# A change to a kernel

A Trainium2 kernel in raw Bass. Each change is traced through the code before it is run; then its result is given, and at the end why.

## The inputs

From the reference program:

~~~python
kernel_name = 'mk_conv_seq_d4_conv_nchw512_r4_ee6c19'
~~~

The reference program's inputs, by name, type and shape:

~~~text
x: float32 [16, 128, 32, 32]
L0_conv_qkv_w: float32 [384, 128]
L0_conv_qkv_b: float32 [384]
L0_conv_proj_w: float32 [128, 128]
L0_conv_proj_b: float32 [128]
L1_conv_s_B: float32 [4, 128, 32, 32]
L2_conv_pre_g: float32 [128]
L2_conv_pre_b: float32 [128]
L2_conv_norm_g: float32 [128]
L2_conv_norm_b: float32 [128]
L2_conv_post_g: float32 [128]
L2_conv_post_b: float32 [128]
L2_conv_pos_emb: float32 [1, 128, 32, 32]
L2_conv_wq: float32 [128, 128]
L2_conv_wk: float32 [128, 128]
L2_conv_wv: float32 [128, 128]
L2_conv_wq0: float32 [64, 128]
L2_conv_wq1: float32 [64, 128]
L2_conv_wk0: float32 [64, 128]
L2_conv_wk1: float32 [64, 128]
L2_conv_wv0: float32 [64, 128]
L2_conv_wv1: float32 [64, 128]
L2_conv_sa_w1: float32 [16, 128, 1, 1]
L2_conv_sa_b1: float32 [16]
L2_conv_sa_w2: float32 [16, 16, 3, 3]
L2_conv_sa_b2: float32 [16]
L2_conv_sa_w3: float32 [1, 16, 1, 1]
L2_conv_sa_b3: float32 [1]
L2_conv_ff_w1: float32 [128, 256]
L2_conv_ff_b1: float32 [128]
L2_conv_ff_w2: float32 [128, 128]
L2_conv_ff_b2: float32 [128]
L2_conv_out_w: float32 [128, 128]
L2_conv_out_b: float32 [128]
L3_conv_Wq: float32 [16, 128]
L3_conv_bq: float32 [16]
L3_conv_Wk: float32 [16, 128]
L3_conv_bk: float32 [16]
L3_conv_Wv: float32 [128, 128]
L3_conv_bv: float32 [128]
L3_conv_gamma: float32 [1]
~~~

## The kernel

This version passes the check below. Parts that the changes do not touch are left out, as marked.

~~~python
from contextlib import ExitStack
import numpy as np
import concourse.bass as bass
from concourse import mybir
F32 = mybir.dt.float32
ACT, ALU, AX = mybir.ActivationFunctionType, mybir.AluOpType, mybir.AxisListType
P = 128
NB = 16
SIDE = 32
N = SIDE * SIDE
KC = N // P
HEADS, HD = 8, P // 8
STYLES = 4
CG = 16
EPS_COV, EPS_GN = 0.01, 1e-6
ROOT_STEPS = 24
class Batch:
    def __init__(self, k, p):
        self.k, self.p = k, p
    def plus(self, n):
        return Batch(self.k, self.p + n)
    def times(self, n, c=0):
        return self.k * (2 * n) + (n * self.p + c)
    def pairs(self, n):
        return self.k * n + (self.p // 2 + 1) * n
    @property
    def parity(self):
        return self.p % 2
    def index(self):
        return (self.k * 2 + self.p) % NB
F16 = mybir.dt.float16
PRODUCTS = [(0, 0), (0, 1), (1, 0)]
REACH = 2.0 ** 15.9
STEP = 2.0 ** 15
LEAST = 1e-30
class Heads:
    def __init__(self, kind, n, first):
        self.kind, self.n, self.first = kind, n, first
        self.width = 32 if kind == "S" else 64
        self.twos = n // 2
SLOTS = 16
LEAD = 3
def timetable(groups):
    n_g = len(groups)
    size = SLOTS * n_g
    mixed = any(g.kind == "D" for g in groups)
    at = []
    add = lambda time, *step: at.append((time, len(at), step))
    SCORE, VALUES, PIECE, EVAC, SCORE2, MAXIMA, MAXIMA2 = 0.05, 0.2, 0.7, 0.38, 0.45, 0.6, 0.8
    begin = 1 if mixed else -5
    for b in range(NB):
        start = b * size
        ahead = start - size
        piece = lambda slot, *step: add(slot + PIECE, *step)
        add(ahead - size + begin + 12.5 if mixed else ahead - size + 4.5, "load", b)
        if b == 0 or not mixed:
            add(ahead + begin - 4 + 0.9, "reach", b)
            piece(ahead + begin - 3, "bound", b)
            add(ahead + begin - 3 + 0.71, "ratio", b)
            add(ahead + begin - 1.5, "scales", b)
        for i in range(4):
            piece(ahead + begin + i, "qk", b, i // 2, i % 2)
        add(ahead + begin + 3.95, "split", b)
        add(ahead + begin + 6.5, "stackstore", b)
        for i in range(6):
            add(ahead + begin + 8.5 + i, "stackload", b, i)
        for i in range(2):
            piece(ahead + (begin + 4 if mixed else 2) + i, "v", b, i)
        if mixed:
            for i in range(2):
                piece(ahead + begin + 6 + i, "vd", b, i)
            for i in range(4):
                piece(ahead + begin + 8 + i, "dqk", b, i // 2, i % 2)
            add(ahead + begin + 12, "dsplit", b)
        for g, group in enumerate(groups):
            first = start + SLOTS * g
            maxima = first - SLOTS - LEAD
            for i in range(16):
                if group.kind == "S":
                    for half, when in ((0, MAXIMA), (1, MAXIMA2)):
                        add(maxima + i + when, "pair", b, g, i // 8, i % 8, half)
                else:
                    add(maxima + i + MAXIMA, "pair", b, g, 0, i // 2, i % 2)
            add(first - LEAD - 1 + 0.95, "lowest", b, g)
            add(first - LEAD + 0.70, "turn", b, g)
            for half in range(2):
                for kc in range(KC):
                    slot = first + KC * half + kc
                    add(slot + SCORE, "score", b, g, half, kc, 0)
                    if group.kind == "S":
                        add(slot + SCORE2, "score", b, g, half, kc, 1)
                    else:
                        add(slot + SCORE + 0.01, "esum", b, g, half, kc)
                    add(slot + 2 + VALUES, "pv", b, g, half, kc)
                add(first + KC * (half + 1) + 1 + EVAC, "evac", b, g, half)
            done = first + SLOTS + 2
            if group.kind == "D":
                piece(done + 2, "dsum", b, g)
                done += 3
            add(done, "sums", b, g)
            add(done + 1.5, "recip", b, g)
            add(done + 1.9, "invstore", b, g)
            add(done + 3.2, "wide", b, g)
            add(done + 4.7, "norm", b, g)
        done = start + size + (13 if mixed else 9)
        for i in range(4):
            piece(done + i, "proj", b, i)
        add(done + 3.9, "store", b)
        add(done + 3.9, "residual", b + 1)
    return [step for _, _, step in sorted(at)]
def numbered(steps, **uses):
    n, out = 0, {}
    for step in steps:
        if step[0] in uses:
            n += uses[step[0]]
            out[step] = n
    return out
def attend(nc, tag, groups, shared, W, x_in, xe_in, res_in, out, scratch, scale_s, scale_d, bias, most, final):
    zero, ident, ones = (shared[n] for n in ("zero", "ident", "ones"))
    n_g = len(groups)
    mixed = any(g.kind == "D" for g in groups)
    d_g = next((g for g, x in enumerate(groups) if x.kind == "D"), None)
    s_heads = sum(g.n for g in groups if g.kind == "S")
    steps = timetable(groups)
    st_n = numbered(steps, qk=1, dqk=1, score=2)
    mr_n = numbered(steps, bound=1, v=1, vd=1, pair=1, turn=1, dsum=1, proj=1)
    pv_n = numbered(steps, pv=1)
    evac_n = numbered(steps, evac=1)
    esum_n = numbered(steps, esum=1)
    wide_n = {}
    wides = 0
    for b in range(NB):
        for g, group in enumerate(groups):
            wides += 64
            wide_n[b, g] = wides
    with ExitStack() as ctx:
        sb = lambda name, shape, dt=F32: ctx.enter_context(nc.sbuf_tensor(f"{tag}_{name}", shape, dt))
        sem = lambda name: nc.alloc_semaphore(f"{tag}_{name}")
        pairs = shared["bank_pairs"]
        mr = [pairs[0], pairs[1]]
        st = [pairs[2][:, 0, :], pairs[2][:, 1, :], pairs[3][:, 0, :]]
        po = pairs[3][:, 1, :]
        flat = lambda t: t.rearrange("p a b -> p (a b)")
        xin = sb("xin", [P, N])
        xe = sb("xe", [P, N]) if mixed else xin
        qkf = sb("qkf", [P, 2, N])
        parts = [sb(f"parts{w}", [P, 2, N], F16) for w in range(2)]
        stack = [[sb(f"stack{w}{p}", [P, s_heads // 2, N], F16) for p in range(2)] for w in range(2)]
        vs = [sb(f"vs{p}", [P, KC, s_heads, 32]) for p in range(2)]
        e = [sb(f"e{i}", [P, 4, 512]) for i in range(4)]
        osb = [[sb(f"osb{p}{g}", [P, N]) for g in range(n_g)] for p in range(2)]
        mx = [sb(f"mx{p}", [P, 2, 2, KC, 2]) for p in range(2)]
        negm = [sb(f"negm{p}", [P, P]) for p in range(2)]
        top, low = sb("top", [P, P], F16), sb("low", [P, P], F16)
# ... lines 155 to 158 left out
        res = sb("res", [P, N]) if res_in is not None else None
        n_w = 4 if mixed else 2
        largest, nothing = sb("largest", [P, n_w]), sb("nothing", [P, n_w])
        xm, wr = sb("xm", [P, 2]), sb("wr", [P, n_w])
# ... lines 163 to 166 left out
        shift = [sb(f"shift{p}", [P, 2]) for p in range(2)]
        if mixed:
            dqf = sb("dqf", [P, 2, N])
            dparts = [[sb(f"dparts{w}{p}", [P, 2, N], F16) for p in range(2)] for w in range(2)]
            vd = [sb(f"vd{p}", [P, KC, P]) for p in range(2)]
            dmax = sb("dmax", [P, N], F16)
            sel = sb("sel", [P, P], F16)
            esum = [sb(f"esum{half}", [P, N])[:, :] for half in range(2)]
            dsum = sb("dsum", [P, 512])
        const_ready, weighed = sem("const_ready"), sem("weighed")
        x_loaded, res_loaded = sem("x_loaded"), sem("res_loaded")
# ... lines 178 to 186 left out
        block = ctx.enter_context(nc.Block())
        n_loads = 2 if mixed else 1
        n_s = 1 + mixed
        set_of = lambda b: 0 if most is not None else b
        half_of = lambda t, half: t[:, 512 * half:512 * half + 512]
        number = lambda b, g: b * n_g + g
        quad = lambda b, g, half, kc: SLOTS * number(b, g) + KC * half + kc
        bank_of = lambda n: st[(n - 1) % 3]
        slot_of = lambda n: mr[(n - 1) % 2]
        smax_n = lambda b, g: 64 * (number(b, g) + 1)
        last_score = lambda b, g: st_n["score", b, g, 1, KC - 1, groups[g].twos - 1]
        exp_of = lambda b, g, half, kc: st_n["score", b, g, half, kc, groups[g].twos - 1]
        last_max = lambda b, g: mr_n["pair", b, g, groups[g].twos - 1, KC - 1, 1]
        @block.sync
        def _(sp):
            if res is not None:
                sp.dma_start(res[:, :], res_in[0]).then_inc(res_loaded, 16)
            for step in steps:
                kind, b = step[:2]
                p = b % 2
                if kind == "load":
                    if b:
                        sp.wait_ge(mr_full, max(mr_n[kind, b - 1, 1] for kind in (("v", "vd") if mixed else ("v",))))
                        sp.wait_ge(st_full, max(st_n[kind, b - 1, 1, 1] for kind in (("qk", "dqk") if mixed else ("qk",))))
                    sp.dma_start(xin[:, :], x_in[b]).then_inc(x_loaded, 16)
                    if mixed:
                        sp.dma_start(xe[:, :], xe_in[b]).then_inc(x_loaded, 16)
                if kind == "residual" and res is not None and b < NB:
                    sp.wait_ge(mr_free, mr_n["proj", b - 1, 3])
                    sp.dma_start(res[:, :], res_in[b]).then_inc(res_loaded, 16)
                if kind == "stackstore":
                    if b:
                        sp.wait_ge(stack_ready, 192 * b)
                    for w in range(2):
                        sp.wait_ge(q_split, 2 * b + w + 1)
                        sp.dma_start(scratch["halves"][w].rearrange("t p n -> p t n"), parts[w][:, :, :]).then_inc(parts_stored, 16)
                if kind == "stackload":
                    w, t = step[2] // 3, step[2] % 3
                    if step[2] == 0:
# ... lines 226 to 228 left out
                        if b > 1:
                            s_last = max(g for g in range(n_g) if groups[g].kind == "S")
                            sp.wait_ge(st_full, last_score(b - 2, s_last))
                    src = scratch["halves"][w][PRODUCTS[t][w]].rearrange("(i two d) n -> two d i n", two=2, d=HD)
                    for h in range(2):
                        at = 64 * h + 16 * t
                        sp.dma_start(stack[w][p][at:at + 16, :, :], src[h]).then_inc(stack_ready, 16)
                if kind == "turn":
                    g = step[2]
                    sp.wait_ge(mr_free, mr_n[step])
                    if groups[g].kind == "S":
                        first, twos = groups[g].first // 2, groups[g].twos
                        for h in range(2):
                            for row, part in ((64 * h + 48, top), (64 * h + 49, low)):
                                sp.dma_start(stack[0][p][row:row + 1, first:first + twos, :],
                                             part[2 * KC * h:2 * KC * h + 2 * KC, :]).then_inc(smax_ready, 16)
                    else:
# ... lines 246 to 250 left out
                if kind == "sums":
# ... lines 252 to 255 left out
                    if groups[g].kind == "S":
                        sp.wait_ge(evacuated, evac_n["evac", b, g, 1])
                        sp.dma_start(sums_t[j % 2][:, :], osb[p][g][16:P:32, :]).then_inc(sums_in, 16)
                    else:
                        sp.wait_ge(mr_free, mr_n["dsum", b, g])
                        sp.dma_start(sums_t[j % 2][:, 0:16], dsum[0:P:32, :]).then_inc(sums_in, 16)
                if kind == "invstore":
                    g = step[2]
# ... lines 264 to 270 left out
                if kind == "wide":
# ... lines 272 to 282 left out
                    else:
                        for half in range(2):
                            for h in range(n):
                                src = scratch["inverse"][j % 2][half:half + 1, 512 * h:512 * h + 512].to_broadcast([rows, 512])
                                sp.dma_start(wide[width * h:width * h + rows, 512 * half:512 * half + 512], src).then_inc(wide_ready, 16)
                if kind == "store":
                    sp.wait_ge(mr_free, mr_n["proj", b, 3])
                    sp.dma_start(out[b], y[:, :]).then_inc(stored, 16)
            sp.wait_ge(stored, 16 * NB)
        @block.gpsimd
        def _(pool):
            nought = zero[:, 0:1].to_broadcast([P, N])
            def halves_of(src, dst, step, at, done):
                nc.gpsimd.tensor_tensor(dst[:, 0, :], src, nought, ALU.add).then_inc(step, 1)
                pool.wait_ge(step, at)
                nc.gpsimd.tensor_tensor(dst[:, 1, :], src, dst[:, 0, :], ALU.subtract).then_inc(done, 1)
            pool.wait_ge(weighed, 6)
            for step in steps:
                kind, b = step[:2]
                p = b % 2
                if kind == "ratio":
                    pool.wait_ge(mr_free, mr_n["bound", b])
                    nc.gpsimd.tensor_tensor(parted[:, 0:n_s], reach[:, 1:1 + n_s], over[:, 0:n_w:3], ALU.mult).then_inc(ratio_step, 1)
                    pool.wait_ge(ratio_step, 2 * b + 1)
# ... lines 307 to 309 left out
                if kind == "scales":
                    pool.wait_ge(factored, 2 * b + 2)
                    for w in range(2):
                        if "qk" in bias:
                            mm = nc.gpsimd.tensor_tensor(shift[b % 2][:, w:w + 1], bias["qk"][w], factor[b % 2][:, w, 0:1], ALU.mult)
                        else:
                            mm = nc.gpsimd.tensor_tensor(shift[b % 2][:, w:w + 1], zero, zero, ALU.add)
                    mm.then_inc(scaled, 1)
                if kind == "split":
                    for w in range(2):
                        pool.wait_ge(st_free, st_n["qk", b, w, 1])
                        if b:
                            pool.wait_ge(parts_stored, 32 * b)
                        halves_of(qkf[:, w, :], parts[w], split_step, 2 * b + w + 1, q_split)
                if kind == "dsplit":
                    for w in range(2):
                        pool.wait_ge(st_free, st_n["dqk", b, w, 1])
                        if b > 1:
                            pool.wait_ge(st_full, last_score(b - 2, d_g))
                        halves_of(dqf[:, w, :], dparts[w][p], dsplit_step, 2 * b + w + 1, d_split)
                if kind == "esum":
                    g, half, kc = step[2:]
                    src, dst = flat(e[quad(b, g, half, kc) % 4][:, 0:2, :]), esum[half]
                    pool.wait_ge(st_free, exp_of(b, g, half, kc))
                    if kc == 0:
                        if b:
                            pool.wait_ge(mr_full, mr_n["dsum", b - 1, g])
                        nc.gpsimd.tensor_tensor(dst, src, nought, ALU.add).then_inc(esum_done, 1)
                    else:
                        pool.wait_ge(esum_done, esum_n[step] - 1)
                        nc.gpsimd.tensor_tensor(dst, src, dst, ALU.add).then_inc(esum_done, 1)
                if kind == "norm":
# ... lines 342 to 344 left out
                    if groups[g].kind == "D":
                        pool.wait_ge(evacuated, evac_n["evac", b, g, 1])
                    nc.gpsimd.tensor_tensor(osb[p][g][:, :], osb[p][g][:, :], wide[:, :], ALU.mult).then_inc(norm_done, 1)
        @block.tensor
        def _(pe):
            pe.wait_ge(const_ready, 7 + 2 * mixed)
            for step in steps:
                kind, b = step[:2]
# ... lines 353 to 358 left out
                if step in st_n:
                    n = st_n[step]
                    if n > 3:
                        pe.wait_ge(st_free, n - 3)
                if kind == "bound":
                    pe.wait_ge(wr_ready, b + 1)
                    nc.tensor.matmul(slot[:, 0, 0:n_w], ones[:, :], wr[:, :], start=True, stop=True).then_inc(mr_full, 1)
                if kind == "qk":
                    w, half = step[2:]
                    if (w, half) == (0, 0):
                        pe.wait_ge(x_loaded, 16 * n_loads * (b + 1))
                    nc.tensor.matmul(bank_of(n), W["qk"][w], half_of(xin, half), start=True, stop=True).then_inc(st_full, 1)
                if kind == "dqk":
                    w, half = step[2:]
                    nc.tensor.matmul(bank_of(n), W["dqk"][w], half_of(xe if w == 0 else xin, half), start=True, stop=True).then_inc(st_full, 1)
                if kind in ("v", "vd"):
                    for c in range(4):
                        at = P * (4 * step[2] + c)
                        mm = nc.tensor.matmul(slot[:, 0, P * c:P * c + P], xin[:, at:at + P], W[kind], start=True, stop=True)
                    mm.then_inc(mr_full, 1)
                if kind == "pair":
                    g, i, qc, half = step[2:]
                    queries, keys = slice(P * qc, P * qc + P), slice(512 * half, 512 * half + 512)
                    if groups[g].kind == "S":
                        if (i, qc, half) == (0, 0, 0):
                            pe.wait_ge(stack_ready, 192 * (b + 1))
                        two = groups[g].first // 2 + i
                        for h in range(2):
                            rows = slice(64 * h, 64 * h + 48)
# ... lines 388 to 397 left out
                    mm.then_inc(mr_full, 1)
                if kind == "turn":
                    g = step[2]
                    pe.wait_ge(neg_ready, number(b, g) + 1)
                    nc.tensor.transpose(slot[:, 0, 0:P], negm[number(b, g) % 2][:, :], ident[:, :]).then_inc(mr_full, 1)
                if kind == "score":
                    g, half, kc, i = step[2:]
                    keys, queries = slice(P * kc, P * kc + P), slice(512 * half, 512 * half + 512)
                    if (half, kc, i) == (0, 0, 0):
                        pe.wait_ge(smax_ready, smax_n(b, g))
                    if groups[g].kind == "S":
                        two = groups[g].first // 2 + i
                        for h in range(2):
                            rows = slice(64 * h, 64 * h + 50)
                            nc.tensor.matmul(bank_of(n - 1 + h), stack[1][p][rows, two, keys], stack[0][p][rows, two, queries],
                                             start=True, stop=True).then_inc(st_full, 1)
                    else:
# ... lines 415 to 419 left out
                        for h in range(2):
                            rows = slice(64 * h, 64 * h + 64)
                            nc.tensor.matmul(bank_of(n - 1 + h), sel[rows, :], dmax[rows, queries],
                                             start=False, stop=True).then_inc(st_full, 1)
                if kind == "pv":
                    g, half, kc = step[2:]
                    width = groups[g].width
                    if kc == 0:
                        if half == 0:
                            pe.wait_ge(mr_free, mr_n["v" if width == 32 else "vd", b, 1])
                        k = evac_n["evac", b, g, half]
                        if k > 1:
                            pe.wait_ge(evacuated, k - 1)
                    pe.wait_ge(st_free, exp_of(b, g, half, kc))
                    src = e[quad(b, g, half, kc) % 4]
                    for h in range(groups[g].n):
                        v = vs[p][:, kc, groups[g].first + h, :] if width == 32 else vd[p][:, kc, 64 * h:64 * h + 64]
                        mm = nc.tensor.matmul(po[width * h:width * h + width, :], v, src[:, h, :], start=(kc == 0), stop=(kc == KC - 1),
                                              skip_group_check=True, tile_position=(0, width * h))
                    mm.then_inc(pv_done, 1)
                if kind == "dsum":
                    g = step[2]
                    pe.wait_ge(esum_done, esum_n["esum", b, g, 1, KC - 1])
                    for i in range(4):
                        mm = nc.tensor.matmul(slot[32 * i:32 * i + 32, 0, :], ones[:, 0:32], half_of(esum[i // 2], i % 2), start=True, stop=True,
                                              skip_group_check=True, tile_position=(0, 32 * i))
                    mm.then_inc(mr_full, 1)
                if kind == "proj":
                    cut = slice(256 * step[2], 256 * step[2] + 256)
                    pe.wait_ge(norm_done, n_g * (b + 1))
                    for g in range(n_g):
                        mm = nc.tensor.matmul(slot[:, 0, 0:256], W["proj"][g], osb[p][g][:, cut], start=(g == 0), stop=(g == n_g - 1))
                    mm.then_inc(mr_full, 1)
        @block.scalar
        def _(act):
            for step in steps:
                kind, b = step[:2]
                p = b % 2
                if kind == "qk":
                    w, half = step[2:]
                    n = st_n[step]
# ... lines 461 to 465 left out
                    nc.scalar.activation(qkf[:, w, 512 * half:512 * half + 512], bank_of(n), ACT.Identity, bias=shift[set_of(b) % 2][:, w:w + 1],
                                         scale=factor[set_of(b) % 2][:, w, 0:1]).then_inc(st_free, 1)
                if kind == "dqk":
                    w, half = step[2:]
                    n = st_n[step]
# ... lines 471 to 473 left out
                    nc.scalar.activation(dqf[:, w, 512 * half:512 * half + 512], bank_of(n), ACT.Identity,
                                         scale=factor[set_of(b) % 2][:, w, 1:2]).then_inc(st_free, 1)
                if kind == "score":
                    g, half, kc, i = step[2:]
                    n = st_n[step]
                    q = quad(b, g, half, kc)
                    if q >= 4 and i == 0:
                        was = q - 4
                        ob, og, oh, ok = was // SLOTS // n_g, was // SLOTS % n_g, was % SLOTS // KC, was % KC
                        act.wait_ge(pv_done, pv_n["pv", ob, og, oh, ok])
                        if groups[og].kind == "D":
                            act.wait_ge(esum_done, esum_n["esum", ob, og, oh, ok])
                    for h in range(2):
                        act.wait_ge(st_full, n - 1 + h)
                        nc.scalar.activation(e[q % 4][:, 2 * i + h, :], bank_of(n - 1 + h), ACT.Exp).then_inc(st_free, 1)
                if kind == "evac":
                    g, half = step[2:]
                    if b > 1:
                        act.wait_ge(mr_full, mr_n["proj", b - 2, 3])
                    act.wait_ge(pv_done, pv_n["pv", b, g, half, KC - 1])
                    nc.scalar.activation(half_of(osb[p][g], half), po, ACT.Copy).then_inc(evacuated, 1)
        @block.vector
        def _(dve):
# ... lines 497 to 502 left out
            nc.vector.memset(wide[:, :], 0.0).then_inc(const_ready, 1)
            if mixed:
                nc.vector.memset(dmax[:, :], 0.0).then_inc(const_ready, 1)
                nc.vector.memset(sel[:, :], 0.0).then_inc(const_ready, 1)
            nc.vector.memset(power[:, :], 0.5).then_inc(weighed, 1)
            nc.vector.memset(rescale[:, 0:1], scale_s).then_inc(weighed, 1)
            nc.vector.memset(rescale[:, 1:2], scale_d).then_inc(weighed, 1)
            weights = W["qk"] + ([W["dqk"][1], W["dqk"][0]] if mixed else [])
            for i, w in enumerate(weights):
                mm = nc.vector.tensor_reduce(largest[:, i:i + 1], w, AX.X, ALU.max, apply_absolute_value=True)
            mm.then_inc(weighed, 1)
            if "qk" in bias:
                for w in range(2):
                    mm = nc.vector.tensor_reduce(nothing[:, w:w + 1], bias["qk"][w], AX.X, ALU.max, apply_absolute_value=True)
                mm.then_inc(weighed, 1)
            else:
# ... lines 519 to 521 left out
            dve.wait_ge(weighed, 6)
            dve.wait_ge(const_ready, 5 + 2 * mixed)
            for p in range(2):
                nc.vector.memset(vs[p][:, :, :, 16:17], 1.0).then_inc(const_ready, 1)
            if mixed:
                for h in range(2):
                    nc.vector.memset(sel[64 * h:64 * h + 2, :], STEP)
            for step in steps:
# ... lines 530 to 534 left out
                if kind == "reach":
                    if b:
                        dve.wait_ge(mr_full, mr_n["bound", b - 1])
                    if most is None:
                        dve.wait_ge(x_loaded, 16 * n_loads * (b + 1))
                        nc.vector.tensor_reduce(xm[:, 0:1], xin[:, :], AX.X, ALU.max, apply_absolute_value=True).then_inc(xm_ready, 1)
                        dve.wait_ge(xm_ready, b + 1)
                    for w in range(n_w):
# ... lines 543 to 546 left out
                if kind == "scales":
                    if b > 1:
                        dve.wait_ge(st_free, st_n["qk", b - 2, 1, 1])
                    dve.wait_ge(balanced, b + 1)
                    nc.vector.reciprocal(turned[:, 0:n_s], balance[:, 0:n_s]).then_inc(turn_step, 1)
# ... lines 552 to 556 left out
                    nc.vector.scalar_tensor_tensor(out=factor[b % 2][:, 1, 0:n_s], in0=over[:, 1:1 + n_s], scalar=REACH, in1=turned[:, 0:n_s],
                                                   op0=ALU.mult, op1=ALU.min).then_inc(factored, 1)
                if kind == "bound":
                    if b:
                        dve.wait_ge(scaled, b)
                    dve.wait_ge(mr_full, n)
                    nc.vector.reciprocal(over[:, :], slot[:, 0, 0:n_w])
                    nc.vector.tensor_copy(reach[:, :], slot[:, 0, 0:n_w]).then_inc(mr_free, 1)
                if kind in ("v", "vd"):
                    blocks = slice(4 * step[2], 4 * step[2] + 4)
                    if b > 1:
                        dve.wait_ge(pv_done, pv_n["pv", b - 2, n_g - 1, 1, KC - 1])
                    dve.wait_ge(mr_full, n)
                    if kind == "v":
                        nc.vector.tensor_copy(vs[p][:, blocks, :, 0:16],
                                              slot[:, 0, :].rearrange("p (c h d) -> p c h d", c=4, d=HD)).then_inc(mr_free, 1)
                    else:
                        nc.vector.tensor_copy(vd[p][:, blocks, :], slot[:, 0, :].rearrange("p (c m) -> p c m", c=4)).then_inc(mr_free, 1)
                if kind == "pair":
                    g, i, qc, half = step[2:]
# ... lines 577 to 579 left out
                    dve.wait_ge(mr_full, n)
                    nc.vector.tensor_reduce(mx[j % 2][:, :, i, qc, half], slot[:, :, :], AX.X, ALU.max).then_inc(mr_free, 1)
                if kind == "lowest":
                    g = step[2]
                    j = number(b, g)
                    dve.wait_ge(mr_free, last_max(b, g))
                    if j > 1:
                        dve.wait_ge(mr_free, mr_n["turn", (j - 2) // n_g, (j - 2) % n_g])
                    twos = groups[g].twos
                    nc.vector.tensor_reduce(negm[j % 2][:, 0:2 * twos * KC].rearrange("p (h i c) -> p h i c", h=2, c=KC), mx[j % 2][:, :, 0:twos, :, :],
                                            AX.X, ALU.max, negate=True).then_inc(neg_ready, 1)
                if kind == "turn":
                    g = step[2]
                    j = number(b, g)
# ... lines 594 to 599 left out
                    nc.vector.scalar_tensor_tensor(out=low[0:rows, :], in0=slot[0:rows, 0, 0:P], scalar=1.0 / STEP, in1=top[0:rows, :],
                                                   op0=ALU.mult, op1=ALU.subtract).then_inc(mr_free, 1)
                if kind == "dsum":
                    if b:
                        dve.wait_ge(sums_in, 16 * (number(b - 1, g) + 1))
                    dve.wait_ge(mr_full, n)
                    nc.vector.tensor_copy(dsum[:, :], slot[:, 0, :]).then_inc(mr_free, 1)
                if kind == "recip":
                    g = step[2]
# ... lines 609 to 613 left out
                    nc.vector.reciprocal(inverse[j % 2][:, 0:cols], sums_t[j % 2][:, 0:cols]).then_inc(inverse_ready, 1)
                if kind == "proj":
                    cut = slice(256 * step[2], 256 * step[2] + 256)
                    if step[2] == 0:
# ... lines 618 to 627 left out
def pipeline(eng, stages, do, images=NB):
    lag = max(x for _, x in stages)
    def turn(k, p):
        for name, late in stages:
            b = Batch(k, p - late)
            if isinstance(k, int) and not 0 <= 2 * k + b.p < images:
                continue
            do(name, b)
    whole = min((lag + 3) // 2 * 2, images)
    for t in range(whole):
        turn(t // 2, t % 2)
    if whole < images:
        with eng.Fori(whole // 2, images // 2) as k:
            turn(k, 0)
            turn(k, 1)
    for t in range(images, images + lag):
        turn(t // 2, t % 2)
def before(b, n=1):
    return not (isinstance(b.k, int) and 2 * b.k + b.p - n < 0)
def statistics(nc, tag, shared, x_in, images, mean, cov):
    with ExitStack() as ctx:
        sb = lambda name, shape: ctx.enter_context(nc.sbuf_tensor(f"{tag}_{name}", shape, F32))
        sem = lambda name: nc.alloc_semaphore(f"{tag}_{name}")
# ... lines 651 to 664 left out
        ident = shared["ident"]
        stages = [("load", 0), ("centre", 0), ("turn", 1), ("gram", 2)]
        @block.sync
        def _(sp):
            def do(name, b):
                if name == "load":
                    row = sp.snap(b.plus(0).k * 2 + b.p) if not isinstance(b.k, int) else 2 * b.k + b.p
                    if before(b, 2):
                        sp.wait_ge(centred, b.times(1, -1))
                    sp.dma_start(x[b.parity][:, :], x_in[row]).then_inc(loaded[b.parity], 16)
            pipeline(sp, stages, do, images)
# ... lines 676 to 710 left out
        def _(pool):
            def do(name, b):
                if name == "centre":
                    pool.wait_ge(minus_ready, b.times(1, 1))
                    if isinstance(b.k, int):
                        at = 2 * b.k + b.p
                        dst = total[:, at:at + 1]
                    else:
                        dst = total[:, bass.ds(b.k * 2 + b.p, 1)]
                    nc.gpsimd.tensor_tensor(dst, minus[b.parity][:, :], shared["zero"], ALU.subtract).then_inc(end_copied, 1)
            pipeline(pool, stages, do, images)
        @block.scalar
        def _(act):
            def do(name, b):
                if name == "centre":
# ... lines 726 to 729 left out
                    nc.scalar.activation(xc[b.parity][:, :], x[b.parity][:, :], ACT.Identity, bias=minus[b.parity][:, :]).then_inc(centred, 1)
                if name == "turn":
                    for half in range(2):
                        act.wait_ge(turned_ready, b.times(2, half + 1))
# ... lines 734 to 738 left out
        def _(pe):
            def do(name, b):
                if name == "turn":
                    pe.wait_ge(centred, b.times(1, 1))
                    for half in range(2):
# ... lines 744 to 764 left out
def whiten(nc, M, shared, mean, cov, move, offset):
    with ExitStack() as ctx:
        sb = lambda name, shape: ctx.enter_context(nc.sbuf_tensor(f"w_{name}", shape, F32))
        sem = lambda name: nc.alloc_semaphore(f"w_{name}")
# ... lines 769 to 772 left out
        inverse = sb("inverse", [P, 2])
        ratio = sb("ratio", [P, 1])
        root = sb("root", [P, 1])
        power = sb("power", [P, 1])
# ... lines 777 to 787 left out
        def _(dve):
# ... lines 789 to 809 left out
            for s in range(2):
                nc.vector.tensor_scalar(yz[:, s, 0, :], a[:, s, :], inverse[:, s:s + 1], None, ALU.mult).then_inc(yz_ready if s else first_ready, 1)
            nc.vector.tensor_tensor(ratio[:, :], trace[:, 1:2], inverse[:, 0:1], ALU.mult).then_inc(ratio_ready, 1)
            with dve.Fori(0, ROOT_STEPS) as k:
                dve.wait_ge(zy_made, k + 1)
# ... lines 815 to 825 left out
        def _(pool):
            pool.wait_ge(ratio_ready, 2)
            nc.gpsimd.tensor_tensor(root[:, :], ratio[:, :], power[:, :], ALU.pow).then_inc(root_ready, 1)
        @block.tensor
        def _(pe):
# ... lines 831 to 850 left out
    def __init__(self, sb, name, gain, shift):
        self.parts = [sb(f"{name}_parts{p}", [P, 12]) for p in range(2)]
        self.pair = [sb(f"{name}_pair{p}", [P, 2]) for p in range(2)]
        self.group = [sb(f"{name}_group{p}", [P, 2]) for p in range(2)]
        self.var = [sb(f"{name}_var{p}", [P, 1]) for p in range(2)]
        self.rstd = [sb(f"{name}_rstd{p}", [P, 1]) for p in range(2)]
        self.a = [sb(f"{name}_a{p}", [P, 1]) for p in range(2)]
        self.b = [sb(f"{name}_b{p}", [P, 1]) for p in range(2)]
        self.gain, self.shift = gain, shift
GN_STEPS = 10
MOST_GN = 65.0
def norm_statistics(nc, dve, g, p, x, b, step, begun):
    at = lambda n: b.times(GN_STEPS, n)
    nc.vector.bn_stats(g.parts[p][:, 0:6], x[:, 0:512]).then_inc(step, 1)
    nc.vector.bn_stats(g.parts[p][:, 6:12], x[:, 512:N]).then_inc(step, 1)
    dve.wait_ge(step, at(2))
    dve.sem_inc(begun, 1)
    nc.vector.bn_aggr(g.pair[p][:, :], g.parts[p][:, :]).then_inc(step, 1)
    dve.wait_ge(step, at(3))
    nc.vector.scalar_tensor_tensor(out=g.pair[p][:, 1:2], in0=g.pair[p][:, 0:1], scalar=g.pair[p][:, 0:1],
                                   in1=g.pair[p][:, 1:2], op0=ALU.mult, op1=ALU.add).then_inc(step, 1)
def norm_variance(nc, dve, g, p, ps, b, step):
    at = lambda n: b.times(GN_STEPS, n)
    nc.vector.tensor_copy(g.group[p][:, :], ps).then_inc(step, 1)
    dve.wait_ge(step, at(5))
    nc.vector.scalar_tensor_tensor(out=g.var[p][:, :], in0=g.group[p][:, 0:1], scalar=g.group[p][:, 0:1],
                                   in1=g.group[p][:, 1:2], op0=ALU.mult, op1=ALU.subtract).then_inc(step, 1)
    dve.wait_ge(step, at(6))
    nc.vector.tensor_scalar(g.var[p][:, :], g.var[p][:, :], -1.0, EPS_GN, ALU.mult, ALU.add).then_inc(step, 1)
def norm_factors(nc, dve, g, p, b, step):
    at = lambda n: b.times(GN_STEPS, n)
    nc.vector.tensor_tensor(g.a[p][:, :], g.rstd[p][:, :], g.gain, ALU.mult).then_inc(step, 1)
    dve.wait_ge(step, at(8))
    nc.vector.scalar_tensor_tensor(out=g.b[p][:, :], in0=g.group[p][:, 0:1], scalar=g.a[p][:, :], in1=g.shift,
                                   op0=ALU.mult, op1=ALU.subtract).then_inc(step, 1)
    dve.wait_ge(step, at(9))
    nc.vector.tensor_scalar(g.b[p][:, :], g.b[p][:, :], -1.0, None, ALU.mult).then_inc(step, 1)
def gate(nc, M, V, shared, halves, move, offset, x_in, pos_in, h_out, normed_out, gated_out, most):
    with ExitStack() as ctx:
        sb = lambda name, shape: ctx.enter_context(nc.sbuf_tensor(f"g_{name}", shape, F32))
        sem = lambda name: nc.alloc_semaphore(f"g_{name}")
# ... lines 892 to 941 left out
            def do(name, b):
                p = b.parity
                if name in ("factors1", "factors2"):
                    g, step, rstd = (g1, step1, rstd1) if name == "factors1" else (g2, step2, rstd2)
                    pool.wait_ge(step, b.times(GN_STEPS, 7))
                    nc.gpsimd.tensor_tensor(g.rstd[p][:, :], g.var[p][:, :], power[:, :], ALU.pow).then_inc(rstd, 1)
                if name == "norm1":
                    pool.wait_ge(xg_ready, b.times(1, 1))
                    if before(b, 2):
                        pool.wait_ge(gated_ready, b.times(1, -1))
                        pool.wait_ge(normed_ready, b.times(1, -1))
                    nc.gpsimd.tensor_tensor(xs[p][:, :], xg[p][:, :], pos[:, :], ALU.add).then_inc(x_ready, 1)
# ... lines 954 to 1041 left out
        def _(dve):
# ... lines 1043 to 1051 left out
            dve.wait_ge(pos_loaded, 16)
            nc.vector.tensor_reduce(rest[:, 2:3], pos[:, :], AX.X, ALU.max, apply_absolute_value=True).then_inc(most_step, 1)
            dve.wait_ge(most_step, 2)
            nc.vector.tensor_tensor(rest[:, 3:4], rest[:, 1:2], rest[:, 2:3], ALU.add).then_inc(most_step, 1)
# ... lines 1056 to 1106 left out
def closing_steps():
    at = []
    add = lambda time, *step: at.append((time, len(at), step))
    SCORE, VALUES, PIECE, MAXIMA = 0.05, 0.2, 0.5, 0.8
# ... lines 1111 to 1114 left out
        for half in range(2):
# ... lines 1116 to 1138 left out
        for half in range(2):
# ... lines 1140 to 1150 left out
def closing(nc, M, V, shared, half_b1, ff_in, h_in, out, scratch):
# ... lines 1152 to 1158 left out
    with ExitStack() as ctx:
        sb = lambda name, shape, dt=F32: ctx.enter_context(nc.sbuf_tensor(f"d_{name}", shape, dt))
        sem = lambda name: nc.alloc_semaphore(f"d_{name}")
# ... lines 1162 to 1178 left out
        vd = pair("vd", [P, KC, P])
        e = [sb(f"e{i}", [P, 2, 512]) for i in range(8)]
        esum = [sb(f"esum{half}", [P, 2, 512]) for half in range(2)]
        mx, negm = pair("mx", [P, KC, 2]), pair("negm", [P, P])
        top, low = sb("top", [KC, P], F16), sb("low", [KC, P], F16)
        dsum, sums_t, inverse = sb("dsum", [64, 512]), pair("sums", [P, KC]), pair("inverse", [P, KC])
# ... lines 1185 to 1207 left out
        def _(sp):
            for step in steps:
# ... lines 1210 to 1234 left out
                if kind == "sums":
                    sp.wait_ge(mr_free, mr_n["dsum", b])
                    if b > 1:
                        sp.wait_ge(inverse_ready, b - 1)
                    sp.dma_start(sums_t[p][:, :], dsum[0:64:32, :]).then_inc(sums_in, 16)
                if kind == "invstore":
                    sp.wait_ge(inverse_ready, b + 1)
# ... lines 1242 to 1255 left out
        def _(pool):
            pool.wait_ge(weighed, 4)
            for step in steps:
# ... lines 1259 to 1263 left out
                if kind == "ratio":
                    pool.wait_ge(mr_free, mr_n["bound", b])
                    nc.gpsimd.tensor_tensor(parted[:, :], reach[:, 1:2], over[:, 0:1], ALU.mult).then_inc(ratio_step, 1)
                    pool.wait_ge(ratio_step, b + 1)
# ... lines 1268 to 1271 left out
                if kind == "split":
                    pool.wait_ge(st_free, st_n["qk", b, 1])
                    if b:
                        pool.wait_ge(stack_ready, 192 * b)
# ... lines 1276 to 1278 left out
                if kind == "esum":
# ... lines 1280 to 1283 left out
                    if kp == 1:
                        if b:
                            pool.wait_ge(mr_full, mr_n["dsum", b - 1])
                        nc.gpsimd.tensor_tensor(dst, flat(e[(q - 1) % 8][:, :, :]), src, ALU.add).then_inc(esum_done, 1)
                    else:
                        pool.wait_ge(esum_done, esum_n[step] - 1)
                        nc.gpsimd.tensor_tensor(dst, dst, src, ALU.add).then_inc(esum_done, 1)
                if kind == "norm":
                    pool.wait_ge(wide_ready, 16 * (b + 1))
                    pool.wait_ge(evacuated, evac_n["evac", b, 1])
                    nc.gpsimd.tensor_tensor(osb[p][:, :], osb[p][:, :], wide[:, :], ALU.mult).then_inc(norm_done, 1)
        @block.tensor
        def _(pe):
            pe.wait_ge(const_ready, 7)
            for step in steps:
# ... lines 1299 to 1363 left out
                if kind == "dsum":
                    pe.wait_ge(esum_done, esum_n["esum", b, 1, 3])
                    for c in range(2):
                        for half in range(2):
# ... lines 1368 to 1371 left out
        def _(act):
            for step in steps:
# ... lines 1374 to 1405 left out
                if kind == "score":
                    half, kp = step[2:]
                    n, q = st_n[step], block_of(b, half, kp)
                    if b:
                        act.wait_ge(pv_done, pv_n["pv", b - 1, half, kp])
                        act.wait_ge(esum_done, added(b - 1, half, kp))
                    for c in range(2):
                        act.wait_ge(st_full, n - 1 + c)
                        nc.scalar.activation(e[q % 8][:, c, :], bank_of(n - 1 + c), ACT.Exp).then_inc(st_free, 1)
                if kind == "evac":
                    if b > 1:
                        act.wait_ge(y_ready, b - 1)
                    act.wait_ge(pv_done, pv_n["pv", b, step[2], 3])
                    nc.scalar.activation(half_of(osb[p], step[2]), po, ACT.Copy).then_inc(evacuated, 1)
                if kind == "zb":
# ... lines 1421 to 1425 left out
        def _(dve):
# ... lines 1427 to 1445 left out
            for step in steps:
# ... lines 1447 to 1478 left out
                if kind == "reach":
                    dve.wait_ge(z_ready, b + 1)
                    if b:
                        dve.wait_ge(mr_full, mr_n["bound", b - 1])
                    nc.vector.tensor_reduce(xm[:, :], z[b % 6][:, :], AX.X, ALU.max, apply_absolute_value=True).then_inc(xm_ready, 1)
                    dve.wait_ge(xm_ready, b + 1)
                    nc.vector.scalar_tensor_tensor(out=wr[:, :], in0=largest[:, :], scalar=xm[:, :], in1=nothing[:, :],
# ... lines 1486 to 1492 left out
                if kind == "scales":
                    if b > 1:
                        dve.wait_ge(st_free, st_n["qk", b - 2, 1])
                    dve.wait_ge(balanced, b + 1)
                    nc.vector.reciprocal(turned[:, :], balance[:, :]).then_inc(turn_step, 1)
# ... lines 1498 to 1502 left out
                if kind == "v":
                    blocks = slice(4 * step[2], 4 * step[2] + 4)
                    if b > 1:
                        dve.wait_ge(pv_done, pv_n["pv", b - 2, 1, 3])
                    dve.wait_ge(mr_full, n)
                    nc.vector.tensor_scalar(vd[p][:, blocks, :], slot[:, 0, :].rearrange("p (c m) -> p c m", c=4), V["d_gamma"], None,
                                            ALU.mult).then_inc(mr_free, 1)
                if kind == "pair":
# ... lines 1511 to 1513 left out
                    dve.wait_ge(mr_full, n)
                    nc.vector.tensor_reduce(mx[p][:, qc, :], slot[:, :, :], AX.X, ALU.max).then_inc(mr_free, 1)
                if kind == "lowest":
                    dve.wait_ge(mr_free, mr_n["pair", b, KC - 1])
                    if b > 1:
                        dve.wait_ge(mr_free, mr_n["turn", b - 2])
                    nc.vector.tensor_reduce(negm[p][:, 0:KC], mx[p][:, :, :], AX.X, ALU.max, negate=True).then_inc(neg_ready, 1)
                if kind == "turn":
                    if b:
# ... lines 1523 to 1528 left out
                if kind == "dsum":
                    if b:
                        dve.wait_ge(sums_in, 16 * b)
                    dve.wait_ge(mr_full, n)
                    nc.vector.tensor_copy(dsum[:, :], slot[0:64, 0, :]).then_inc(mr_free, 1)
                if kind == "recip":
                    if b > 1:
# ... lines 1536 to 1544 left out
def padded_heads(w):
    t = np.zeros((2, 4, 32, w.shape[0]), w.dtype)
    t[:, :, :HD] = w.T.reshape(2, 4, HD, w.shape[0])
    return t.reshape(2, P, w.shape[0])
# ... lines 1549 to 1603 left out
def packed(named):
    where, at = {}, 0
    for n, a in named.items():
        a = a if a.ndim == 2 else a[:, None]
        where[n] = (a.shape[0], at, at + a.shape[1])
        at += a.shape[1]
    out = np.zeros((P, at), np.float32)
    for n, a in named.items():
        rows, first, last = where[n]
        out[:rows, first:last] = a if a.ndim == 2 else a[:, None]
    return out, where
def program(nc, x, style, pos, mats, vecs, at, vat, out, scratch):
    with ExitStack() as ctx:
        sb = lambda name, shape: ctx.enter_context(nc.sbuf_tensor(name, shape, F32))
        sem = lambda name: ctx.enter_context(nc.semaphore(name))
# ... lines 1619 to 1627 left out
        M = {n: wt[0:rows, a:b] for n, (rows, a, b) in at.items()}
        V = {n: vt[0:rows, a:b] for n, (rows, a, b) in vat.items()}
        bank_pairs = [ctx.enter_context(nc.psum_tensor(f"banks{i}", [P, 2, 512], F32))[:, :, :] for i in range(4)]
# ... lines 1631 to 1636 left out
            def _(sp):
                sp.dma_start(wt[:, :], mats).then_inc(constants_loaded, 16)
                sp.dma_start(vt[:, :], vecs).then_inc(constants_loaded, 16)
            @block.tensor
            def _(pe):
                pe.wait_ge(constants_loaded, 32)
                nc.tensor.matmul(ps[:, 0:1], M["a_proj0"], V["a_vb0"], start=True, stop=False)
                nc.tensor.matmul(ps[:, 0:1], M["a_proj1"], V["a_vb1"], start=False, stop=True).then_inc(product_made, 1)
            @block.vector
            def _(dve):
                nc.vector.memset(zero, 0.0).then_inc(setup_made, 1)
                dve.wait_ge(constants_loaded, 32)
                for dst, src in zip(halves + [half_b1], (V["c_s1b"], V["c_s2b"], V["c_s3b"], V["c_ff_b1"])):
                    nc.vector.tensor_scalar(dst, src, 0.5, None, ALU.mult).then_inc(setup_made, 1)
                dve.wait_ge(product_made, 1)
                nc.vector.tensor_tensor(a_out, ps[:, 0:1], V["a_pb"], ALU.add).then_inc(setup_made, 1)
                dve.wait_ge(setup_made, 6)
# ... lines 1654 to 1659 left out
        with ExitStack() as inner:
            sb = lambda name, shape: inner.enter_context(nc.sbuf_tensor(name, shape, F32))
# ... lines 1662 to 1681 left out
def kernel(**inputs):
# ... lines 1683 to 1694 left out
    given = [nc.dram_tensor(n, a.shape, F32, kind="ExternalInput").ap() for n, a in arrays.items()]
    out = nc.dram_tensor("out_image", (NB, P, N), F32, kind="ExternalOutput").ap()
    between = lambda name, shape, dt: nc.dram_tensor(name, shape, dt, kind="Internal").ap()
# ... lines 1698 to 1704 left out
~~~

## The check

Each version is built for the chip and then run in the instruction-level simulator with its race detector on. The run must end, and the outputs must be finite and agree with the reference within bounds. A version can fail by a data race, a semaphore race, a deadlock, NaN or inf, wrong values, a read of memory that it has not written, or a refusal by the build. The simulator fills memory that was never written with NaN and refuses most reads of bytes that still belong to an earlier tile.

## Change 1, to the kernel above

~~~diff
--- before.py
+++ after.py
@@ -40,38 +40,48 @@
         self.twos = n // 2
 SLOTS = 16
 LEAD = 3
+TIMES = {
+    "score": 0.05, "pv": 0.2, "evac": 0.38, "score2": 0.45, "max": 0.6, "max2": 0.02, "begin": -5, "qk": (0, 1, 0.7), "v": (7, 1, 0.25),
+    "vd": (0, 1, 0.7), "dqk": (0, 1, 0.7), "done": 9, "proj": (0, 1, 0.25), "turn": (0, 1, 0.25), "dsum": (0, 1, 0.7),
+    "bound": (0, 1, 0.25), "esum": 0.06}
+TIMES_MIXED = {
+    "score": 0.15, "pv": 0.33, "evac": 0.88, "score2": 0.47, "max": 0.01, "max2": 0.32, "begin": 12, "qk": (-5, 1, 0.93), "v": (6, 1, 0.3),
+    "vd": (0, 2, 0.51), "dqk": (16, 1, 0.77), "done": 25, "proj": (0, 1, 0.77), "turn": (0, 1, 0.69), "dsum": (-2, 1, 0.3),
+    "bound": (0, 1, 0.51), "esum": 0.94}
 def timetable(groups):
     n_g = len(groups)
     size = SLOTS * n_g
     mixed = any(g.kind == "D" for g in groups)
     at = []
     add = lambda time, *step: at.append((time, len(at), step))
-    SCORE, VALUES, PIECE, EVAC, SCORE2, MAXIMA, MAXIMA2 = 0.05, 0.2, 0.7, 0.38, 0.45, 0.6, 0.8
-    begin = 1 if mixed else -5
+    A = TIMES_MIXED if mixed else TIMES
+    SCORE, VALUES, EVAC, SCORE2, MAXIMA, MAXIMA2 = A["score"], A["pv"], A["evac"], A["score2"], A["max"], A["max2"]
+    begin = A["begin"]
     for b in range(NB):
         start = b * size
         ahead = start - size
-        piece = lambda slot, *step: add(slot + PIECE, *step)
-        add(ahead - size + begin + 12.5 if mixed else ahead - size + 4.5, "load", b)
+        piece = lambda slot, i, *step: add(slot + A[step[0]][0] + A[step[0]][1] * i + A[step[0]][2], *step)
+        add(ahead - size + begin + max(A[k][0] + A[k][1] * n + 0.98 for k, n in (("qk", 3), ("v", 1), ("dqk", 3 * mixed), ("vd", mixed))), "load", b)
         if b == 0 or not mixed:
             add(ahead + begin - 4 + 0.9, "reach", b)
-            piece(ahead + begin - 3, "bound", b)
-            add(ahead + begin - 3 + 0.71, "ratio", b)
+            piece(ahead + begin - 3, 0, "bound", b)
+            add(ahead + begin - 3 + A["bound"][2] + 0.005, "ratio", b)
             add(ahead + begin - 1.5, "scales", b)
         for i in range(4):
-            piece(ahead + begin + i, "qk", b, i // 2, i % 2)
-        add(ahead + begin + 3.95, "split", b)
-        add(ahead + begin + 6.5, "stackstore", b)
+            piece(ahead + begin, i, "qk", b, i // 2, i % 2)
+        ready = ahead + begin + A["qk"][1] * 3
+        add(ready + 0.95, "split", b)
+        add(ready + 3.5, "stackstore", b)
         for i in range(6):
-            add(ahead + begin + 8.5 + i, "stackload", b, i)
+            add(ready + 5.5 + i, "stackload", b, i)
         for i in range(2):
-            piece(ahead + (begin + 4 if mixed else 2) + i, "v", b, i)
+            piece(ahead + begin, i, "v", b, i)
         if mixed:
             for i in range(2):
-                piece(ahead + begin + 6 + i, "vd", b, i)
+                piece(ahead + begin, i, "vd", b, i)
             for i in range(4):
-                piece(ahead + begin + 8 + i, "dqk", b, i // 2, i % 2)
-            add(ahead + begin + 12, "dsplit", b)
+                piece(ahead + begin, i, "dqk", b, i // 2, i % 2)
+            add(ahead + begin + A["dqk"][0] + A["dqk"][1] * 3 + 1, "dsplit", b)
         for g, group in enumerate(groups):
             first = start + SLOTS * g
             maxima = first - SLOTS - LEAD
@@ -82,7 +92,7 @@
                 else:
                     add(maxima + i + MAXIMA, "pair", b, g, 0, i // 2, i % 2)
             add(first - LEAD - 1 + 0.95, "lowest", b, g)
-            add(first - LEAD + 0.70, "turn", b, g)
+            add(first - LEAD + A["turn"][0] + A["turn"][2], "turn", b, g)
             for half in range(2):
                 for kc in range(KC):
                     slot = first + KC * half + kc
@@ -90,23 +100,23 @@
                     if group.kind == "S":
                         add(slot + SCORE2, "score", b, g, half, kc, 1)
                     else:
-                        add(slot + SCORE + 0.01, "esum", b, g, half, kc)
+                        add(slot + A["esum"], "esum", b, g, half, kc)
                     add(slot + 2 + VALUES, "pv", b, g, half, kc)
                 add(first + KC * (half + 1) + 1 + EVAC, "evac", b, g, half)
             done = first + SLOTS + 2
             if group.kind == "D":
-                piece(done + 2, "dsum", b, g)
+                piece(done + 2, 0, "dsum", b, g)
                 done += 3
             add(done, "sums", b, g)
             add(done + 1.5, "recip", b, g)
             add(done + 1.9, "invstore", b, g)
             add(done + 3.2, "wide", b, g)
             add(done + 4.7, "norm", b, g)
-        done = start + size + (13 if mixed else 9)
+        done = start + size + A["done"]
         for i in range(4):
-            piece(done + i, "proj", b, i)
-        add(done + 3.9, "store", b)
-        add(done + 3.9, "residual", b + 1)
+            piece(done, i, "proj", b, i)
+        add(done + A["proj"][1] * 3 + 0.9, "store", b)
+        add(done + A["proj"][1] * 3 + 0.9, "residual", b + 1)
     return [step for _, _, step in sorted(at)]
 def numbered(steps, **uses):
     n, out = 0, {}
~~~

### Trace

1. The diff, hunk by hunk.
- Hunk 1 adds `TIMES` and `TIMES_MIXED`, swaps the constants for table look-ups, sets `begin` to -5 (plain) or 12 (mixed), and moves, among others, `load`, `bound`, `ratio`, `qk`, `split`, `stackstore`, `stackload`, `v`, `vd`, `dqk`, `dsplit`.
- Hunk 2 moves `turn`. Hunk 3 moves `esum`, `dsum`, `proj`, `store` and `residual`.
- No buffer or shape changes. Only the order of `steps`, and therefore `st_n`, `mr_n`, the bank that each step uses and the order on every queue, changes.

2. Arithmetic of `piece`. The new signature is `slot, i, *step`, and `A[step[0]]` exists for qk, v, vd, dqk, bound, dsum and proj in both tables. `max(... ("dqk", 3 * mixed), ("vd", mixed))` multiplies by a bool, which is legal. In the plain table, dqk gives 0+0+0.98 and does no harm.

3. Plain timetable, relative to `ahead + begin` = T, with T = start - size - 5.
- bound T-2.75, ratio T-2.745, scales T-1.5, reach T-3.1.
- qk T+0.7, 1.7, 2.7, 3.7; split T+3.95; stackstore T+6.5; stackloads T+8.5 to 13.5; v T+7.25, 8.25.
- load: max(3.98, 8.98, 0.98, 0.98) = 8.98, at ahead-size+begin+8.98, which is T-size+8.98.
The load of b must follow the qk and v of b-1 that it waits for. v(b-1,1) stands at T-size+8.25 and qk(b-1) ends at T-size+3.7. Both precede 8.98. The pe queue does not issue load, so the load waits only on earlier pe work.

4. Does every plain x reader follow load b? `reach` waits x_loaded for b+1, and `qk` does too; v comes after qk in PE order. `reach` of b is at T-3.1, load at T-size+8.98. With size at least 16 that is T-7.02 or earlier, so it precedes.

Does xin also get read by reach b-1 before load b overwrites it? The load waits qk of b-1. qk's ACT evacuation is not needed for this. The qk matmul at b-1 is behind `bound` b-1 on PE, which waits wr_ready, which follows the reach reduction. Closed where `most` is None; with `most` given, xin is not read by reach.

5. Plain order of the pairs and turn, for the first group. For a plain group first = start, maxima = start-19. pair half 0 at maxima+i+0.6, half 1 at maxima+i+0.02. So half 1 now precedes half 0 for every i.
Question: does any code assume half 0 first? PE: `if (i, qc, half) == (0, 0, 0): pe.wait_ge(stack_ready, 192 * (b + 1))`. The wait stands only on half 0. With half 1 first, pair (0,0,1) is issued at maxima+0.02, before the pair that holds the wait at maxima+0.6.
The matmuls of that pair read `stack[w][p]` for rows 0 to 47 and 64 to 111, which the twelve stackload DMAs write, without a `stack_ready` wait for this image.

6. Does some earlier PE wait cover stack_ready 192*(b+1)? For b = 0, PE work before pair (0,0,0,0,1) is bound, qk, v and nothing that follows the stackload. PE waits there: `const_ready`, `wr_ready`, `x_loaded`, `st_free`, and the omitted lines 353 to 358, which set `slot` and probably wait mr_free for n-2. The v evacuation on DVE does not wait the stack; stackload is in SP order after stackstore, which waits q_split.Nothing printed there orders PE behind `stack_ready`. The omitted lines sit before the st/bound branches, and the printed wait for the stack carries exactly the condition `(0, 0, 0)`. In the passing order, half 0 at +0.6 came before half 1 at +0.8, so that wait headed all sixteen pair steps.

7. Numbers for n_g = 2, b = 0 (two `a_proj` weights suggest two groups; the call itself is not printed): start 0, T = -37. v ends at -28.75, stackloads at -28.5 to -23.5, pair (0,0,0,0,1) at -18.98, pair (0,0,0,0,0) at -18.4. The timetable places the loads earlier, but these are positions in per-engine programs, not times. PE can reach the pair as soon as v's slots are evacuated, while SP is still waiting on `q_split` and the store to `scratch`. The Trainium skill's page on DMA (Bandwidth & Descriptors) gives the full completion increment as the ordering available to a kernel author, and PE has not waited for it. So write of `stack` and read by PE are unordered. For later images, waits on older scores or `smax_ready` count other DMAs and other semaphores; they do not carry 192*(b+1).

8. The tail of the same reversal. `last_max = mr_n["pair", b, g, twos - 1, KC - 1, 1]` names half 1. On the plain table the last pair is now half 0: maxima+15.6 = first-3.4, against half 1 at first-3.98.
- `lowest` at first-3.05 waits `mr_free >= last_max`, then reduces all of `mx[j % 2][:, :, 0:twos, :, :]`, half 0 of qc 7 included.
- The reduction writing that half is the DVE instruction shortly before, with a larger `mr_n`, and nothing awaits it. The Trainium skill (VectorE: DVE Perf Modes) warns that the drain does not make a same-engine read after write safe without a semaphore. Here is a second unordered pair, on every image of a plain group.

9. Does the mixed table have the same reversal? max 0.01 is below max2 0.32, so half 0 leads and both facts hold there. For D groups `pair` uses `i // 2, i % 2`, so half 0 leads too.

10. Mixed positions, size 32, B = ahead+12 = start-20.
- qk: B-4.07 to -1.07; split B+0.95; stackstore B+3.5; stackload B+5.5 to 10.5, that is start-14.5 to -9.5. The S pairs of a first group start at start-18.99 and PE waits there for the stack.
- Could this be a cycle? SP must pass everything before the stackloads without needing a PE step behind that pair. Among the items in SP's way are sums, wide and invstore of b-1 group 0: evac half 1 of that group is at (start-32)+17.88 = start-14.12, its sums at start-14. These lie after the first stackload (-14.5) but before the last five. `sums` waits `evacuated`, which needs the last pv at start-32+17.33 = start-14.67, behind PE's pair at -18.99. PE would hold there for stackloads which SP has queued behind `sums` at -14.11. Correction of step 10: `ready` is B+3, so stackloads run B+8.5 to B+13.5. With two mixed groups, S first, that would be start-11.5 onward, behind `sums` at start-14, and a cycle would follow. With three groups (size 48, B = start-36) the loads are at start-27.5 to -22.5, before the pair at start-19, and dqk ends at start-16.23, before D pairs at start+13. The group list is in left-out lines, so this closes neither way and carries no weight as a finding.

12. Other moves. Plain evac at first+9.38 follows the last pv at first+9.2; mixed 9.88 follows 9.33. Plain proj at start+size+9.25 follows norm at +6.7. Mixed proj at +25.77 follows norm at +9.7, and evac of b+2 still waits `mr_n["proj", b - 2, 3]`. `esum` keeps its `exp_of` wait, and pv comes later. These close.

13. Weighing. The reversed halves in `TIMES` leave PE reading `stack` unordered with its DMAs at the first pair of a plain group, and later leave `lowest` reading `mx` without the last reduction's increment. The first is met earliest; the unwritten bytes might also surface as NaN at image 0. A mixed cycle is possible but rests on an unseen group count. The forecast is a data race.

Verdict before the run: it fails with a data race (chance of passing: 6 in 100).

### Result

The version read memory that it had not written, or went out of bounds.

~~~text
RuntimeError: Attempt to read data for sbuf tensor a_stack00 (id: 13) accessed memory that's uninitialized
~~~

## Trying a fix

Steps 5 and 6 found it: `a_stack00` is `stack[0][0]`, read uninitialized by a half 1 pair ahead of the `stack_ready` wait. Exchanging the two times in `TIMES` restores half order at both that wait and step 8's `last_max`, covering left-out lines likely keyed alike.

~~~diff
--- before.py
+++ after.py
@@ -42,5 +42,5 @@
 LEAD = 3
 TIMES = {
-    "score": 0.05, "pv": 0.2, "evac": 0.38, "score2": 0.45, "max": 0.6, "max2": 0.02, "begin": -5, "qk": (0, 1, 0.7), "v": (7, 1, 0.25),
+    "score": 0.05, "pv": 0.2, "evac": 0.38, "score2": 0.45, "max": 0.02, "max2": 0.6, "begin": -5, "qk": (0, 1, 0.7), "v": (7, 1, 0.25),
     "vd": (0, 1, 0.7), "dqk": (0, 1, 0.7), "done": 9, "proj": (0, 1, 0.25), "turn": (0, 1, 0.25), "dsum": (0, 1, 0.7),
     "bound": (0, 1, 0.25), "esum": 0.06}
~~~

Half 0 now stands at 0.02 and half 1 at 0.6, so the first pair holds the wait and the last is the one `last_max` names. The occupied positions stay the same and no count or space changes. The remaining risk is a fault in the mixed timetable that the early stop hid; with three groups its `stackload` steps stand before the pairs, so a pass is likely. Chance of passing: 88 in 100.

The patched version passed the check.

The run confirms that half 0 first ends the early read; the patched version was not run on a chip. The patch cures the fault and keeps the slot positions, giving up only half 1 going first. That left-out lines are keyed alike stays a guess, and `last_max` was not tested alone. Guarding the wait by `(i, qc)` and taking the later half in `last_max` would mend the two printed places; it was not run, and would be enough only if no left-out line needs one half to come first.

## Why change 1 failed

A wait placed on one named step protects nothing that its queue issues before that step. The rule comes from the code and the message. Before the change, 0.6 stood before 0.8, so the guarded step came first.

On a chip (not run) nothing would hold this read back: image 0 could read leftover bytes and later images possibly older stacks, giving wrong maxima as softmax shifts.

The trace in hindsight. Steps 5 to 7 reached the cause. Step 13 went wrong in turning it into an outcome: "The forecast is a data race", with unwritten bytes only "might also surface as NaN". Step 7 had noted SP "still waiting on `q_split` and the store to `scratch`", but did not ask whether anything else writes `stack[0][0]` before the read at image 0. In the printed code nothing does: the `turn` DMAs, to rows 48 and 49 of each half, come later. The loads must wait for ACT, Pool and a DRAM round trip, so the likely outcome was a read of never-written memory, which the check refuses by itself.

Step 10's possible mixed cycle did not occur: the patched version keeps `TIMES_MIXED` unchanged, and its run ends. Step 10 also kept split at B+0.95 and stackstore at B+3.5 after its correction to `ready` = B+3; they are B+3.95 and B+6.5. Its "`sums` at -14.11" is also wrong, since `sums` stands at start-14 as the step itself had said. Step 6's "all sixteen pair steps" is a miscount: an S group has 16 slots of two halves, so 32 `pair` steps. Step 8's second unordered pair stood in the failing version, though no run reported it; in the patched version half 1 is last again.

To carry over. When a timetable change reorders steps, check each wait guarded by one particular index and each "last" lookup against the new first and last steps. If the unguarded read comes in the first image, ask whether the buffer has been written at all before calling it a race.
